# State-space layers followed by top-two routed experts with a shared expert

A Trainium2 kernel in Tile, and a series of changes to it. Each change is traced through the code, then its result is given.

The kernel normalises and modulates eight sequences, runs them through stacked state-space layers in 128-token chunks, routes each token to two experts and adds a shared expert. A Python loop over `t` issues the layers: each turn fills `do` with stage functions, calls them in the sequence of `ORDER`, and advances the `enter` generators that prepare each sequence. The tail of the layers, the router, the shared expert and the first expert tiles are cut into pieces that `arrange` issues by estimated start time, needs and free PSUM banks. Rows are scattered by indirect DMA into `xg`, processed in 256-row tiles, scattered into `yg`, and finally gated and added to `xs[b]`. Tile derives the semaphores and gives out pool slots, so a reader waits for its writer and a first write waits for a free slot.

## The inputs

The reference program's inputs, by name, type and shape:

~~~text
L0_attn_x: float32 [8, 512, 128]
L0_attn_W_in: float32 [4, 128, 776]
L0_attn_conv_w: float32 [4, 512, 4]
L0_attn_conv_b: float32 [4, 512]
L0_attn_dt_bias: float32 [4, 8]
L0_attn_A_log: float32 [4, 8]
L0_attn_D: float32 [4, 8]
L0_attn_gate_norm_w: float32 [4, 256]
L0_attn_W_out: float32 [4, 256, 128]
L0_attn_block_norm_w: float32 [4, 128]
L0_attn_final_norm_w: float32 [128]
L0_ffn_norm_weight: float32 [128]
L0_ffn_router_w: float32 [8, 128]
L0_ffn_sw1: float32 [128, 512]
L0_ffn_sb1: float32 [512]
L0_ffn_sw2: float32 [512, 128]
L0_ffn_sb2: float32 [128]
L0_ffn_ew1: float32 [8, 128, 512]
L0_ffn_eb1: float32 [8, 512]
L0_ffn_ew2: float32 [8, 512, 128]
L0_ffn_eb2: float32 [8, 128]
L0_c: float32 [8, 128]
L0_wmod: float32 [128, 768]
~~~

## The kernel

This version passes the check below. Parts that the changes do not touch are left out, as marked.

~~~python
from contextlib import ExitStack
import concourse.bass as bass
import concourse.tile as tile
from concourse import mybir
from concourse._compat import with_exitstack
from concourse.masks import make_identity
F32 = mybir.dt.float32
I32 = mybir.dt.int32
AF = mybir.ActivationFunctionType
ALU = mybir.AluOpType
AX = mybir.AxisListType
PSUM = bass.MemoryType.PSUM
P = 128
Q = 128
HD = 32
GROUP = 2
TT = 256
LEAD = 4
XB = 5
ROOTS = (1, 3, 3, 3)
SCALES = ("DVE", "DVE", "POOL", "POOL")
LAYERS = ("POOL", "POOL", "ACT", "ACT")
LAGS = (0.0, 0.0, 0.0, 0.0, 0.0, .6, .6, 0.2, 4, 3, 4)
ORDER = (
    "state out scale ssturn rows diff add0 squares silu1 exp mix decay silu0 first fade weigh ss dtturn tap1 mask "
    "bias dt sexp po oscale gram gate log0 log1 power dtcopy turns early next sscopy steps rate sums send turned "
    "square log2 turn srows px tap2 conv add1 log3 log4 tap3 pz"
).split()
LOG1P = (
# ... lines 30 to 67 left out
):
    nc = tc.nc
    B, L, DM = x.shape
    NL, _, NPROJ = W_in.shape
    DI = W_out.shape[1]
    NH = D.shape[1]
    E, _, FH = ew1.shape
    NC = L // Q
    NB = DI // P
    NX = NB + 2
    KT = conv_w.shape[2]
    HB = P // HD
    FK = FH // P
    DT0 = NPROJ - NH
    E1 = E + 1
    T = B * L
    ER = T
    NT = (2 * T + E * (TT - 1)) // TT
    RW = DM + 2
# ... lines 87 to 90 left out
    const = ctx.enter_context(tc.tile_pool(name="const", bufs=1))
    stay = ctx.enter_context(tc.tile_pool(name="stay", bufs=B // 2))
    small = ctx.enter_context(tc.tile_pool(name="small", bufs=4))
    norm = ctx.enter_context(tc.tile_pool(name="norm", bufs=4))
    into = ctx.enter_context(tc.tile_pool(name="into", bufs=3))
    cT = const.tile([P, B], F32, name="cT")
    wm = const.tile([P, 6 * DM], F32, name="wm")
    bw = const.tile([P, NL + 1], F32, name="bw")
    nw = bw[:, NL:]
    gw = const.tile([P, NL, NB], F32, name="gw")
    cw = const.tile([P, NL, NX, KT], F32, name="cw")
    cbias = const.tile([P, NL, NX], F32, name="cbias")
    dtb = const.tile([P, NL, NH], F32, name="dtb")
    negA = const.tile([P, NL, NH], F32, name="negA")
    Dch = const.tile([P, NL, NB], F32, name="Dch")
    fw = const.tile([P, DM], F32, name="fw")
# ... lines 107 to 113 left out
    ident = const.tile([P, P], F32, name="ident")
    make_identity(nc, ident)
    ones = const.tile([P, P], F32, name="ones")
    nc.gpsimd.memset(ones, 1.0)
    upto = const.tile([P, P], F32, name="upto")
# ... lines 119 to 121 left out
    sel = const.tile([P, 2], F32, name="sel")
    nc.gpsimd.tensor_add(sel, ident[:, 0 : P : 2 * HD], ident[:, HD : P : 2 * HD])
    unread = const.tile([P, DM], F32, name="unread")
    mhalf = const.tile([P, 2 * NC], F32, name="mhalf")
    nc.gpsimd.memset(mhalf, -0.5)
    sc = const.tile([P, B], F32, name="sc")
    nc.scalar.activation(sc, cT, AF.Silu)
    scb = const.tile([P, B, P], F32, name="scb")
# ... lines 130 to 150 left out
    def step(gen):
        return gen is not None and next(gen, gen) is not gen
    def finish(gen):
        while step(gen):
            pass
    def rsqrt(dst, src, scale, eps):
        nc.gpsimd.tensor_scalar(dst, src, scale, eps, ALU.mult, ALU.add)
        nc.gpsimd.tensor_tensor(dst, dst, mhalf[:, : dst.shape[1]], ALU.pow)
    def squares(ht, ss):
        for s in range(NC):
            nc.scalar.activation(unread, ht[:, s, :], AF.Square, accum_out=ss[:, s : s + 1])
    def layernorm_mod(xt, scale, shift, ht, name, on_pool):
        st = small.tile([P, NC, 6], F32, tag="st", name=f"st{name}")
        mv = small.tile([P, NC, 2], F32, tag="mv", name=f"mv{name}")
        rs = small.tile([P, NC], F32, tag="rs", name=f"rs{name}")
        off = small.tile([P, G2], F32, tag="poff", name=f"off{name}")[:, :NC]
        for s in range(NC):
            nc.vector.bn_stats(st[:, s, :], xt[:, s, :])
        for s in range(NC):
            nc.vector.bn_aggr(mv[:, s, :], st[:, s, :])
        yield
        rsqrt(rs, mv[:, :, 1], 1.0, 1e-5)
        if on_pool:
            eng = nc.gpsimd
            for s in range(NC):
                eng.tensor_scalar(
                    ht[:, s, :], xt[:, s, :], mv[:, s, 0:1], rs[:, s : s + 1], ALU.subtract, ALU.mult
                )
        else:
            eng = nc.vector
            nc.gpsimd.tensor_mul(off, mv[:, :, 0], rs)
            nc.gpsimd.tensor_scalar_mul(off, off, -1.0)
            yield
            for s in range(NC):
                nc.scalar.activation(
                    ht[:, s, :], xt[:, s, :], AF.Identity, bias=off[:, s : s + 1], scale=rs[:, s : s + 1]
                )
        yield
        eng.tensor_mul(ht, ht, scale.unsqueeze(1).to_broadcast([P, NC, DM]))
        eng.tensor_add(ht, ht, shift.unsqueeze(1).to_broadcast([P, NC, DM]))
        yield
    def rms_transposed(b, eps, wcol, name, bank, pool, on_pool=False):
        ht = hs[b]
        ss = small.tile([P, NC], F32, tag="ss", name=f"ss{name}")
        squares(ht, ss)
        yield
        rs = small.tile([P, NC], F32, tag="rs", name=f"rr{name}")
        rsqrt(rs, ss, 1.0 / DM, eps)
        yield
        hn = norm.tile([P, NC, DM], F32, tag="hn", name=f"hn{name}")
        for s in range(NC):
            if on_pool:
                nc.gpsimd.tensor_scalar_mul(hn[:, s, :], ht[:, s, :], rs[:, s : s + 1])
            else:
                nc.scalar.activation(hn[:, s, :], ht[:, s, :], AF.Copy, scale=rs[:, s : s + 1])
        yield
        pt = bank(f"pt{name}")
        for s in range(NC):
            nc.tensor.transpose(pt[:, s * P : (s + 1) * P], hn[:, s, :], ident)
        hT = pool.tile([P, L], F32, tag="hT", name=f"hT{name}")
        nc.scalar.activation(hT, pt[:, :L], AF.Copy, scale=wcol)
        hTs[b] = hT
    hTs, hp, xp, xs = {}, {}, {}, {}
    G2 = 2 * NC
    fp = ctx.enter_context(tc.tile_pool(name="fp", bufs=1))
    fx = ctx.enter_context(tc.tile_pool(name="fx", bufs=B // 2))
    frow = ctx.enter_context(tc.tile_pool(name="frow", bufs=2))
    f2 = ctx.enter_context(tc.tile_pool(name="f2", bufs=2))
    lists = ctx.enter_context(tc.tile_pool(name="lists", bufs=1, space=bass.MemoryType.DRAM))
    rwT = fp.tile([P, E], F32, name="rwT")
    b1 = fp.tile([P, E1, FK], F32, name="b1")
    b2 = fp.tile([P, DM], F32, name="b2")
    rank = fp.tile([P, E], F32, name="rank")
    below = fp.tile([P, P], F32, name="below")
    base = fp.tile([P, E], F32, name="base")
    tok = fp.tile([P, G2], F32, name="tok")
    blank = fp.tile([P, 2, RW], F32, name="blank")
    taken = [fp.tile([P, E], F32, name="taken0")]
    xg = lists.tile([E * ER + TT, RW], F32, name="xg")
    yg = lists.tile([2 * T + NT * TT, DM], F32, name="yg")
    mods = lists.tile([B, 4, DM], F32, name="mods")
# ... lines 232 to 244 left out
    def prepare_experts(pool):
# ... lines 246 to 248 left out
        mod, mag = (pool.tile([P, NH, Q], F32, tag="dV", name=n)[:, :4, :DM] for n in ("mod", "mag"))
# ... lines 250 to 266 left out
        yield
        nc.sync.dma_start(mods, mod[:B])
        yield
        with nc.allow_non_contiguous_dma(reason="small parameters, laid out once"):
            nc.sync.dma_start(rwT, router_w.rearrange("e d -> d e"))
            nc.sync.dma_start(b1[:, :E, :], eb1.rearrange("e (k p) -> p e k", p=P))
            nc.sync.dma_start(b1[:, E, :], sb1.rearrange("(k p) -> p k", p=P))
        nc.sync.dma_start(b2, sb2.partition_broadcast(P))
        yield
    hTx = {}
    sets = [(b, b + 1) for b in range(0, B, 2)]
    scratch = {"scb": scb.rearrange("p b q -> p (b q)"), "wm": wm}
    def carve(name, *dims):
        n = 1
        for d in dims:
            n *= d
        v, scratch[name] = scratch[name][:, :n], scratch[name][:, n:]
        return v if len(dims) == 1 else v.rearrange("p (a b) -> p a b", b=dims[1])
    def power(v, name, on_pool):
        n = v.shape[1]
        y = small.tile([P, G2], F32, tag="py", name=f"py{name}")[:, :n]
# ... lines 288 to 290 left out
        t = small.tile([P, G2], F32, tag="pt", name=f"pt{name}")[:, :n]
# ... lines 292 to 298 left out
    def one(engine, cost):
        return ((engine, cost),)
    def root(on_pool):
        return one("POOL", 1.75) if on_pool else one("DVE", 2.2)
    def mean_squares(h, eps, name, on_pool):
        n = h.shape[1]
        ss = small.tile([P, G2], F32, tag="pss", name=f"pss{name}")[:, :n]
# ... lines 306 to 310 left out
        v = small.tile([P, G2], F32, tag="pv", name=f"pv{name}")[:, :n]
# ... lines 312 to 314 left out
    def rejoin(g):
# ... lines 316 to 321 left out
        for b in seqs:
            md.append(norm.tile([P, NC, DM], F32, tag="hn", name=f"md{b}"))
# ... lines 324 to 349 left out
        mv = small.tile([P, G2, 2], F32, tag="pmv", name=f"mvF{g}")[:, :n]
        for i in range(len(seqs)):
            yield one("DVE", 1.3), (), None
            st = small.tile([P, NC, 6], F32, tag="st", name=f"stF{g}_{i}")
# ... lines 354 to 358 left out
        v = small.tile([P, G2], F32, tag="pv", name=f"pvL{g}")[:, :n]
# ... lines 360 to 363 left out
        off = small.tile([P, G2], F32, tag="poff", name=f"off{g}")[:, :n]
# ... lines 365 to 385 left out
        rows = [frow.tile([P, G2, RW], F32, tag=f"row{c}", name=f"row{c}_{g}") for c in range(2)]
        for c in range(2):
            nc.scalar.activation(rows[c][:, :, DM + 1], tok[:, :n], AF.Copy, bias=float(c * T + b0 * L))
        for j in range(n):
            if j % 2 == 0:
                yield one("ACT", 0.75), (), None
            nc.scalar.activation(rows[0][:, j, :DM], h[:, j, :], AF.Copy, scale=rs[:, j : j + 1])
        for i, b in enumerate(seqs):
            t = parts[i]
            yield one("PE", 0.5), (), None, ("pt", b), None
            pt = pbank(f"ptF{b}")
            for s in range(NC):
                nc.tensor.transpose(pt[:, s * P : (s + 1) * P], rows[0][:, i * NC + s, :DM], ident)
            yield one("ACT", 0.7), (), None, None, ("pt", b)
            hTx[b] = h[:, t, :].rearrange("p s d -> p (s d)")
            nc.scalar.activation(hTx[b], pt[:, :L], AF.Copy, scale=nw)
            yield one("DVE", 0.75), (), None
            nc.vector.tensor_copy(rows[1][:, t, :DM], rows[0][:, t, :DM])
        yield one("PE", 0.25 * n), (), ("routed", g), ("pr", g), None
        pr = pbank(f"pr{g}")
        for j in range(n):
            nc.tensor.matmul(
                pr[:, j * E : (j + 1) * E],
                hTx[b0 + j // NC][:, j % NC * P : (j % NC + 1) * P],
                rwT,
# ... lines 411 to 413 left out
        def t3(tag):
            return f2.tile([P, G2, E], F32, tag=tag, name=f"{tag}{g}")[:, :n]
        def t2(tag):
            return f2.tile([P, G2], F32, tag=tag, name=f"{tag}{g}")[:, :n]
        def wide(col):
            return col.unsqueeze(2).to_broadcast([P, n, E])
# ... lines 420 to 452 left out
        taken.append(fp.tile([P, E], F32, name=f"taken{g + 1}"))
        nc.vector.tensor_add(taken[g + 1], before[:, n - 1, :], mx[:, n - 1, :])
        yield one("PE", 0.5), (), None, ("pos", g), None
        pp = pbank(f"pos{g}")
        nc.tensor.matmul(pp[:, :m], below, mx.rearrange("p s e -> p (s e)"), start=True, stop=False)
        nc.tensor.matmul(pp[:, :m], ones, before.rearrange("p s e -> p (s e)"), start=False, stop=True)
        yield one("DVE", 2.6), (), ("sorted", g), None, ("pos", g)
        den = t2("den")
        nc.vector.scalar_tensor_tensor(den, m1, 1e-6, m2, ALU.add, ALU.add)
        nc.vector.reciprocal(den, den)
        for c, w in enumerate((m1, m2)):
            nc.vector.tensor_mul(rows[c][:, :, DM], w, den)
        pos = rest
        nc.vector.tensor_add(
            pos, pp[:, :m].rearrange("p (s e) -> p s e", e=E), base.unsqueeze(1).to_broadcast([P, n, E])
        )
        for c, oh in enumerate((oh1, oh2)):
            nc.vector.tensor_mul(oh, oh, pos)
            ix = frow.tile([P, G2], mybir.dt.uint32, tag=f"ix{c}", name=f"ix{c}_{g}")[:, :n]
            at = t2(f"at{c}")
            nc.vector.tensor_reduce(at, oh, AX.X, ALU.add)
            nc.vector.tensor_copy(ix, at)
            for j in range(n):
                scatters.append((g, rows[c][:, j, :], ix[:, j : j + 1]))
    scatters = []
    def send():
        for g, seqs in enumerate(sets):
            for k in range(2 * NC * len(seqs)):
                last = k == 2 * NC * len(seqs) - 1
                yield one("POOL", 1.27), (("sorted", g),), ("sent", g) if last else None
                of, row, ix = scatters.pop(0)
                assert of == g
                i = scatter(xg, row, ix, "rows")
                tc.add_to_no_dep_group(f"rows{g}", i)
    def scatter(to, of, ix, group):
        nc.gpsimd.nop()
        i = nc.gpsimd.indirect_dma_start(
            out=to, out_offset=bass.IndirectOffsetOnAxis(ap=ix, axis=0), in_=of, in_offset=None
        )
        tc.declare_no_dep(i.ins, group=group, reason="the rows that they write are distinct")
        tc.add_to_no_dep_group(group, i.ins)
        return i.ins
    front = ctx.enter_context(ExitStack())
    xbp = front.enter_context(tc.tile_pool(name="xbp", bufs=XB, side="right"))
    psP = front.enter_context(tc.tile_pool(name="psP", bufs=3, space=PSUM))
    wip = front.enter_context(tc.tile_pool(name="wip", bufs=2, side="right"))
    spare, pools, pick = [], {"P": psP}, ["P"]
    def pbank(name):
        pool, tag = pools[pick[0]], "p"
        if spare:
            pool, tag = spare[0]
            spare.append(spare.pop(0))
        return pool.tile([P, 512], F32, tag=tag, name=name)
    accs, w12 = {}, []
    home = {b: g for g, seqs in enumerate(sets) for b in seqs}
    hds, phs, pes = {}, {}, {}
    def shared_products():
        for b in range(B + 1):
            for k in range(FK if b < B else 0):
                yield one("PE", 0.87), (("routed", home[b]), ("weights", 0)), ("ph", b, k), ("ph", b, k), None
                phs[b, k] = ph = pbank(f"phs{b}_{k}")
                nc.tensor.matmul(ph[:, :L], w12[0][:, k * P : (k + 1) * P], hTx[b], start=True, stop=True)
            for s in range(NC if b else 0):
                yield (
                    one("PE", 0.9),
                    (("hidden", b - 1),),
                    ("pe", b - 1) if s == NC - 1 else None,
                    ("pe", b - 1) if s == 0 else None,
                    None,
                )
                if s == 0:
                    hd, pes[b - 1] = hds.pop(b - 1), pbank(f"pes{b - 1}")
                for k in range(FK):
                    nc.tensor.matmul(
                        pes[b - 1][:, s * DM : (s + 1) * DM],
                        hd[:, k, s * P : (s + 1) * P],
                        w12[1][:, k * P : (k + 1) * P],
                        start=(k == 0),
                        stop=(k == FK - 1),
                    )
    def shared_copies():
        for b in range(B + 1):
            for k in range(FK if b < B else 0):
                needs = (("ph", b, k),)
                if k == 0 and b < XB:
                    needs = (("ph", b, k), ("out", (NL * B - XB + b + 1) * NC - 1))
                yield one("ACT", 0.69), needs, ("hidden", b) if k == FK - 1 else None, None, ("ph", b, k)
                if k == 0:
                    hds[b] = xbp.tile([P, NX, L], F32, tag="xbc", name=f"hds{b}")
                ph = phs.pop((b, k))
                nc.scalar.activation(hds[b][:, k, :], ph[:, :L], AF.Relu, bias=b1[:, E, k : k + 1])
            if b:
                yield one("ACT", 0.6), (("pe", b - 1),), None, None, ("pe", b - 1)
                accs[b - 1] = hp[(b - 1) // 2][:, (b - 1) % 2]
                nc.scalar.copy(accs[b - 1].rearrange("p s d -> p (s d)"), pes.pop(b - 1))
    tab, done = {}, []
    def tables(k):
        g, j0, j1 = batches[k]
        n = j1 - j0
        def wide(v):
            return v.unsqueeze(1).to_broadcast([P, n, E])
        def cols(name, *dims):
            return fc.tile([P, *dims], F32, name=f"{name}{k}")
        yield one("PE", 0.3), (("taken", g), ("done", k - 1)), None, ("pn", k), None
        pn = pbank(f"pn{k}")
        nc.tensor.matmul(pn[:, :E], ones, taken[g], start=True, stop=True)
        yield one("DVE", 4.0), (), None, None, ("pn", k)
        full, c, ends, starts, off = cols("full", E, ER // TT), *(cols(v, E) for v in ("c", "ends", "starts", "off"))
        nc.vector.tensor_tensor(
            full, pn[:, :E].unsqueeze(2).to_broadcast([P, E, ER // TT]), ahead[g == len(sets)], ALU.is_gt
        )
        nc.vector.tensor_reduce(c, full, AX.X, ALU.add)
        if k:
            nc.vector.tensor_sub(c, c, done[-1])
        nc.vector.tensor_copy(ends, c)
        for e in range(1, E):
            nc.vector.tensor_add(ends[:, e : e + 1], ends[:, e - 1 : e], c[:, e : e + 1])
        nc.vector.tensor_sub(starts, ends, c)
        if k:
            nc.vector.tensor_sub(off, starts, done[-1])
        else:
            off = starts
        yield one("DVE", 4.5), (), None
        mine, past = cols("mine", n, E), cols("past", n, E)
        nc.vector.tensor_tensor(past, tiles[:, :n], wide(ends), ALU.is_ge)
        nc.vector.tensor_tensor(mine, tiles[:, :n], wide(starts), ALU.is_ge)
        nc.vector.tensor_sub(mine, mine, past)
        at, ex, row = (cols(v, n) for v in ("at", "ex", "row"))
        nc.vector.tensor_reduce(ex, past, AX.X, ALU.add)
        nc.vector.tensor_tensor(past, tiles[:, :n], wide(off), ALU.subtract)
        nc.vector.tensor_mul(past, past, mine)
        nc.vector.tensor_reduce(at, past, AX.X, ALU.add)
        nc.vector.tensor_scalar_mul(row, ex, float(ER))
        nc.vector.scalar_tensor_tensor(row, at, float(TT), row, ALU.mult, ALU.add)
        nc.vector.tensor_scalar_min(ex, ex, float(E - 1))
        tab["to", k] = to = fc.tile([P, 2, n], mybir.dt.int32, name=f"to{k}")
        nc.vector.tensor_copy(to[:1, 0, :], ex[:1])
        nc.vector.tensor_copy(to[:1, 1, :], row[:1])
        tab["b1", k] = bs = cols("bs", n, FK)
        for f in range(FK):
            yield one("DVE", 0.2 + 0.025 * n), (), ("tab", k) if f == FK - 1 else None
            nc.vector.tensor_mul(past, mine, wide(b1[:, :E, f]))
            nc.vector.tensor_reduce(bs[:, :, f], past, AX.X, ALU.add)
        if g < len(sets):
            yield one("DVE", 0.7), (), ("done", k)
            nc.vector.tensor_scalar(off, starts, -1.0, float(n), ALU.mult, ALU.add)
            nc.vector.scalar_tensor_tensor(off, off, 0.0, c, ALU.max, ALU.min)
            done.append(cols("done", E))
            if k:
                nc.vector.tensor_add(done[k], off, done[k - 1])
            else:
                nc.vector.tensor_copy(done[k], off)
    free, when, due, heads = {}, {}, set(), []
    rings, dropped = {"P": (3, [])}, set()
    def advance(h):
        h["next"] = next(h["of"], None)
    def stream(of, lag, serial, gives):
        due.update(gives)
        heads.append(dict(of=of, lag=lag, serial=serial, at=0.0))
        advance(heads[-1])
    def ring_of(take):
        for name in ("T",) if take[0] == "turn" else ("P", "D"):
            if name in rings:
                depth, held = rings[name]
                if len(held) < depth or held[-depth] in dropped:
                    return name
        return None
    def arrange(last):
        while any(h["next"] is not None for h in last):
            best = None
            for h in heads:
                if h["next"] is None:
                    continue
                chain, needs, _, take, _ = (*h["next"], None, None)[:5]
                if any(k in due for k in needs) or take is not None and ring_of(take) is None:
                    continue
                start = max([free.get(chain[0][0], 0.0), h["at"]] + [when.get(k, 0.0) for k in needs])
                if best is None or start + h["lag"] < best[0]:
                    best = start + h["lag"], start, h
            _, at, h = best
            chain, _, gives, take, drop = (*h["next"], None, None)[:5]
            if take is not None:
                pick[0] = ring_of(take)
                rings[pick[0]][1].append(take)
            dropped.add(drop)
            for engine, cost in chain:
                at = max(at, free.get(engine, 0.0)) + cost
                free[engine] = at
            if gives is not None:
# ... lines 642 to 646 left out
    with ExitStack() as actx:
        wp = actx.enter_context(tc.tile_pool(name="wp", bufs=2))
        htp = actx.enter_context(tc.tile_pool(name="htp", bufs=4))
        szp = actx.enter_context(tc.tile_pool(name="szp", bufs=4))
        grp = actx.enter_context(tc.tile_pool(name="grp", bufs=3))
        wk = actx.enter_context(tc.tile_pool(name="wk", bufs=2))
        w3 = actx.enter_context(tc.tile_pool(name="w3", bufs=3))
        df = actx.enter_context(tc.tile_pool(name="df", bufs=6))
        rows = actx.enter_context(tc.tile_pool(name="rows", bufs=3, space=bass.MemoryType.DRAM))
        psX = actx.enter_context(tc.tile_pool(name="psX", bufs=1, space=PSUM))
        psY = actx.enter_context(tc.tile_pool(name="psY", bufs=2, space=PSUM))
        psO = actx.enter_context(tc.tile_pool(name="psO", bufs=2, space=PSUM))
        U = NL * B
        NI = U * NC
# ... lines 661 to 667 left out
        def load_weights(l):
            Wi[l] = wip.tile([P, NPROJ], F32, tag="Wi", name=f"Wi{l}")
            nc.sync.dma_start(Wi[l], W_in[l])
            Wo[l] = wp.tile([P, NB, DM], F32, tag="Wo", name=f"Wo{l}")
            nc.sync.dma_start(Wo[l], W_out[l].rearrange("(k p) m -> p k m", p=P))
        def scale_weights(l):
            dg[l] = wp.tile([P, NB, P], F32, tag="dg", name=f"dg{l}")
            for k in range(NB):
                nc.gpsimd.tensor_scalar_mul(Wo[l][:, k, :], Wo[l][:, k, :], gw[:, l, k : k + 1])
                nc.gpsimd.tensor_scalar_mul(dg[l][:, k, :], ident, Dch[:, l, k : k + 1])
        def load_x(b):
            if b % 2 == 0:
                xp[b // 2] = fx.tile([P, 2, NC, DM], F32, tag="x", name=f"x{b}")
                hp[b // 2] = stay.tile([P, 2, NC, DM], F32, tag="h", name=f"h{b}")
            xs[b] = xp[b // 2][:, b % 2]
            nc.sync.dma_start(xs[b], x[b].rearrange("(s p) d -> p s d", p=P))
        def enter(b):
            xt = xs[b]
            yield
            pm = pbank(f"pmA{b}")
            nc.tensor.matmul(pm[:, : 2 * DM], scb[:, b, :], wm[:, : 2 * DM], start=True, stop=True)
            md = into.tile([P, 2, DM], F32, tag="md", name=f"mdA{b}")
            nc.scalar.copy(md[:, 0, :], pm[:, :DM])
            nc.scalar.activation(md[:, 1, :], pm[:, DM : 2 * DM], AF.Copy, bias=1.0)
            hs[b] = ht = hp[b // 2][:, b % 2]
            idle = 0 < b < 5
            yield from layernorm_mod(xt, md[:, 1, :], md[:, 0, :], ht, f"A{b}", idle)
            yield from rms_transposed(b, 1e-5, bw[:, 0:1], f"A{b}", pbank, htp, on_pool=idle)
            hT[b] = hTs.pop(b)
        def renorm_squares(u):
            ss[u] = small.tile([P, NC], F32, tag="ss", name=f"ss_{u}")
            squares(hs[u % B], ss[u])
        def renorm_rate(u):
            rss[u] = small.tile([P, NC], F32, tag="rs", name=f"rr_{u}")
            rsqrt(rss[u], ss.pop(u), 1.0 / DM, 1e-5)
        def renorm_scale(u):
            hns[u] = norm.tile([P, NC, DM], F32, tag="hn", name=f"hn_{u}")
            rs = rss.pop(u)
            for s in range(NC):
                nc.scalar.activation(hns[u][:, s, :], hs[u % B][:, s, :], AF.Copy, scale=rs[:, s : s + 1])
        def renorm_turn(u):
# ... lines 709 to 713 left out
            hT[u + B] = htp.tile([P, L], F32, tag="hT", name=f"hT_{u}")
            nc.scalar.activation(hT[u + B], pt[:, :L], AF.Copy, scale=bw[:, l : l + 1])
        def project_x(v, k):
            l = v // B
            px[v, k] = pbank(f"px{v}_{k}")
            c0 = DI + k * P
            nc.tensor.matmul(px[v, k][:, :L], Wi[l][:, c0 : c0 + P], hT[v], start=True, stop=True)
        def project_z(v, k):
            l = v // B
            pz[v, k] = pbank(f"pz{v}_{k}")
            nc.tensor.matmul(pz[v, k][:, :L], Wi[l][:, k * P : (k + 1) * P], hT[v], start=True, stop=True)
        def conv_first(v, k):
            l = v // B
            if k == 0:
                xbc[v] = xbp.tile([P, NX, L], F32, tag="xbc", name=f"xbc{v}")
            nc.scalar.activation(
                xbc[v][:, k, :],
                px[v, k][:, :L],
                AF.Identity,
                bias=cbias[:, l, k : k + 1],
                scale=cw[:, l, k, KT - 1 : KT],
            )
# ... lines 736 to 745 left out
        def silu(v, half):
            if half == 0:
                sz[v] = szp.tile([P, NB, L], F32, tag="sz", name=f"sz{v}")
            ks = slice(half * NX // 2, (half + 1) * NX // 2)
            nc.scalar.activation(xbc[v][:, ks, :], xbc[v][:, ks, :], AF.Silu)
            nc.scalar.activation(sz[v][:, half, :], pz.pop((v, half))[:, :L], AF.Silu)
# ... lines 752 to 776 left out
        def dt_rows_out(v):
            r = pdr[v]
            pdr[v] = wk.tile([P, Q], F32, tag="pdr", name=f"pdr{v}", bufs=1)
            nc.scalar.copy(pdr[v], r)
        def turn_dt(v):
            pp = last_po[0][:, 260 : 260 + P]
            nc.tensor.transpose(pp, pdr.pop(v), ident)
            pdt[v] = pp.rearrange("p (s h) -> p s h", h=HD)[:, :, HD - NH :]
        def dt_bias_add(v):
            l = v // B
            g, bi = divmod(v, GROUP)
            if bi == 0:
                vs[g] = grp.tile([P, GROUP, n], F32, tag="v", name=f"v{g}", bufs=2)
# ... lines 790 to 794 left out
        def softplus_exp(g):
            us[g] = u = grp.tile([P, GROUP * n], F32, tag="u", name=f"u{g}", bufs=2)
            nc.scalar.activation(u, vs[g].rearrange("p g n -> p (g n)"), AF.Abs)
            nc.scalar.activation(u, u, AF.Exp, scale=-1.0)
        def softplus_log(g, to, ks):
            u, m = us[g], GROUP * n
            for k in ks:
                if k == len(LOG1P) - 1:
                    nc.vector.tensor_scalar_mul(to, u, LOG1P[k])
                else:
                    nc.vector.scalar_tensor_tensor(to, ts[g], LOG1P[k], u, ALU.add, ALU.mult)
                ts[g] = to
        def softplus_end(g):
# ... lines 808 to 812 left out
            aa[g] = grp.tile([P, m], F32, tag="a", name=f"a{g}", bufs=2)
# ... lines 814 to 818 left out
            dts[g] = grp.tile([P, 2, m], F32, tag="dt", name=f"dt{g}")
            nc.vector.tensor_copy(dts[g][:, 0, :], u)
        def temp(g):
            return last_po[0][:, 400 : 400 + GROUP * n]
        def softplus_log_ab(g):
            softplus_log(g, temp(g), range(8, -1, -1))
        def softplus_all(g):
            softplus_log(g, pbank(f"sp{g}")[:, : GROUP * n], range(8, -1, -1))
            softplus_end(g)
# ... lines 828 to 834 left out
        def sums_b(g):
            m = GROUP * n
            pc = pcs.pop(g)
            cums[g] = grp.tile([P, m], F32, tag="cum", name=f"cum{g}")
            nc.vector.tensor_copy(cums[g], pc[:, :m])
            edec[g] = ed = grp.tile([P, 2, m], F32, tag="edec", name=f"edec{g}")
            nc.vector.tensor_tensor(ed[:, 0, :], pc[:, m : 2 * m], cums[g], ALU.subtract)
            ct = wk.tile([P, 2, Q], F32, tag="ct", name=f"ct{g}", bufs=1)
# ... lines 843 to 846 left out
            crow[g] = rows.tile([2, m, Q], F32, tag="crow", name=f"crow{g}")
# ... lines 848 to 852 left out
        def where(i):
            u, s = divmod(i, NC)
            g, bi = divmod(u, GROUP)
            return u, s, g, bi * n + s * NH
        def decay_rows(i):
            u, s, g, h0 = where(i)
            dV[i] = df.tile([P, NH, Q], F32, tag="dV", name=f"dV{i}")
            nc.sync.dma_start(dV[i], crow[g][0, h0 : h0 + NH, :].partition_broadcast(P))
            if s == 1:
                ecum[u] = wk.tile([P, NB, NC - 1, Q], F32, tag="ecum", name=f"ecum{u}")
# ... lines 863 to 869 left out
        def whole(i):
            return NH if i < NI - LEAD * NC + 3 else NH // 2
# ... lines 872 to 896 left out
        def item_slice(i):
            s = i % NC
            return slice(s * Q, (s + 1) * Q)
        def ptx(i):
            if i not in px3:
                px3[i] = psX.tile([P, 512], F32, tag="x", name=f"ptx{i}")
            return px3[i]
# ... lines 904 to 912 left out
        def transposed(i):
            pt = turned.pop(i)
            xTs[i] = w3.tile([P, DI + P], F32, tag="xT", name=f"xT{i}")
            nc.scalar.copy(xTs[i][:, : pt.shape[1]], pt)
        def weigh(i):
# ... lines 918 to 920 left out
            xds[i] = w3.tile([P, 2, NH, HD], F32, tag="xd", name=f"xd{i}")
# ... lines 922 to 925 left out
            )
        def gram(i):
            u, s, g, h0 = where(i)
            t = item_slice(i)
            pg[i] = ptx(i + 1)[:, DI + P :]
            nc.tensor.matmul(pg[i], xbc[u][:, NB, t], xbc[u][:, NB + 1, t], start=True, stop=True)
        def mix(i):
            Ms[i] = dV.pop(i)
            nc.vector.tensor_mul(Ms[i], Ms[i], pg.pop(i).unsqueeze(1).to_broadcast([P, NH, Q]))
        def state_out(i):
            u, s, g, h0 = where(i)
            t = item_slice(i)
            py[i] = psY.tile([P, 2 * NB, Q], F32, tag="y", name=f"py{i}")
# ... lines 939 to 958 left out
        def state_decay(i):
# ... lines 960 to 962 left out
            st[i] = wk.tile([P, DI], F32, tag="st", name=f"st{i}")
# ... lines 964 to 969 left out
        def state_fade(i):
            u, s, g, h0 = where(i)
            if s:
                nc.vector.tensor_mul(py[i][:, :NB, :], py[i][:, :NB, :], ecum[u][:, :, s - 1, :])
# ... lines 974 to 1006 left out
        def gate(i):
            u, s, g, h0 = where(i)
            gs[i] = wk.tile([P, NB, Q], F32, tag="g", name=f"g{i}")
            nc.vector.tensor_mul(gs[i], py.pop(i)[:, :NB, :], sz[u][:, :, item_slice(i)])
        def square(i):
            sqs[i] = wk.tile([P, NB, Q], F32, tag="sq", name=f"sq{i}", bufs=3)
            nc.scalar.activation(sqs[i], gs[i], AF.Square)
        def square_sums(i):
            if i % 2:
                full = py[i + 1] if i + 1 in py else psY.tile([P, 2 * NB, Q], F32, tag="y", name=f"pn{i}")
# ... lines 1017 to 1027 left out
        def square_sums_out(i):
            if i % 2:
                pnS[i] = wk.tile([P, Q], F32, tag="pn", name=f"pnS{i}", bufs=1)
                nc.scalar.copy(pnS[i], pns.pop(i))
        def square_sums_turn(i):
            if i % 2:
                nc.tensor.matmul(po[i // 2][:, 2 * DM : 2 * DM + 2], pnS.pop(i), sel, start=True, stop=True)
        def project_out(i):
# ... lines 1036 to 1038 left out
            if c == 0:
                po[i // 2] = psO.tile([P, 512], F32, tag="o", name=f"po{i}")
# ... lines 1041 to 1046 left out
        def out_scale(i):
            if i % 2:
                rs = small.tile([P, 2], F32, tag="rg", name=f"rg{i}")
                nc.vector.tensor_scalar(rs, po[i // 2][:, 2 * DM : 2 * DM + 2], 1.0 / DI, 1e-5, ALU.mult, ALU.add)
                po[i // 2] = po[i // 2], rs
        def out_power(i):
            if i % 2:
                rs = po[i // 2][1]
                nc.gpsimd.tensor_tensor(rs, rs, mhalf[:, 0:2], ALU.pow)
# ... lines 1056 to 1063 left out
        def item(i):
            return 0 <= i < NI
        def unit(v):
            return 0 <= v < U
# ... lines 1068 to 1073 left out
        def stage(kind, p):
# ... lines 1075 to 1079 left out
            if kind == "end" and at == 0 and 2 < g <= U // GROUP:
                softplus_end(g - 1)
        def early(p):
            for g in range(first):
                at = p - GROUP * NC * g
                if g >= 2 and at == 7:
                    softplus_log_ab(g)
                if g < 2 and at == 8:
                    softplus_all(g)
        fixed = actx.enter_context(ExitStack())
        fixed.enter_context(tc.manual_schedule())
        gens = {}
        def steps():
            for key in list(gens):
                if not step(gens[key]):
                    del gens[key]
        EARLY = 9
        three = ((psP, "p"), (psY, "y"), (psO, "o"))
        spare.extend((*three, *three, three[0]))
        TAIL = NI - NC * LEAD
        for t in range(-NC * LEAD - EARLY, TAIL):
# ... lines 1101 to 1112 left out
            vc, jc = divmod(p - 1, NC)
            if (p + 2 * NC) % (NC * B) == 0 and unit(p // NC + 2):
                load_weights((p // NC + 2) // B)
            if p % (NC * B) == NC and unit(v):
                scale_weights(v // B)
            if p == NC:
                nc.scalar.activation(negA, negA, AF.Exp)
                nc.scalar.mul(negA, negA, -1.0)
            if (p + EARLY) % NC == 0 and 0 <= (p + EARLY) // NC < B:
                gens[(p + EARLY) // NC] = enter((p + EARLY) // NC)
            u, s = divmod(t, NC)
            def later(w):
                return unit(w) and w + B < U
            do = {}
            def on(when, **fns):
                if when:
                    do.update(fns)
            on(item(t + 4), rows=lambda: decay_rows(t + 4))
            on(j == 3 and unit(v - 1), silu1=lambda: silu(v - 1, 1))
            on(j == 2 and unit(v - 1), silu0=lambda: silu(v - 1, 0))
# ... lines 1133 to 1169 left out
            on(True, sexp=lambda: stage("exp", p), early=lambda: early(p), send=lambda: stage("end", p))
            on(True, srows=lambda: stage("rows", p))
            g, at = divmod(p, GROUP * NC)
            if at in (5, 7) and first <= g < U // GROUP:
                for k in range(4 if at == 5 else 5):
                    on(True, **{f"log{k}": lambda k=k: softplus_log(g, temp(g), ((8 if at == 5 else 4) - k,))})
            on(unit(v), px=lambda: project_x(v, j), conv=lambda: conv_first(v, j))
            on(j in (1, 2) and unit(v - 1), pz=lambda: project_z(v - 1, j - 1))
            for name in ORDER:
                if name in do:
                    do[name]()
        last = U - 1
        lanes = {e: [] for e in ("PE", "DVE", "ACT", "POOL")}
        def piece(chain, fn, needs=(), gives=None, take=None, drop=None):
            lanes[chain[0][0]].append((chain, needs, gives, take, drop, fn))
        def expert_weights():
            for k, w in enumerate((sw1, sw2.rearrange("(k p) o -> p k o", p=P))):
                w12.append(wip.tile([P, NPROJ], F32, tag="Wi", name=f"ws{k}")[:, :FH])
                dst = w12[k] if k == 0 else w12[k].rearrange("p (k o) -> p k o", o=DM)
                nc.sync.dma_start(dst, w)
        def taps():
            for d in range(1, KT):
                conv_tap(last, NX - 1, d)
# ... lines 1193 to 1272 left out
        def lane(pieces):
            for *head, fn in pieces:
                yield tuple(head)
                fn()
# ... lines 1277 to 1291 left out
    fc = ctx.enter_context(tc.tile_pool(name="fc", bufs=1))
    fh = ctx.enter_context(tc.tile_pool(name="fh", bufs=2))
    fw3_bufs = 4
    fw3 = ctx.enter_context(tc.tile_pool(name="fw3", bufs=fw3_bufs))
    psT = ctx.enter_context(tc.tile_pool(name="psT", bufs=2, space=PSUM))
    psD = ctx.enter_context(tc.tile_pool(name="psD", bufs=3, space=PSUM))
    pools["D"], rings["D"] = psD, (3, [])
    rings["T"] = (2, [])
    ahead = [fc.tile([P, E, ER // TT], F32, name=f"ahead{k}") for k in range(2)]
    tiles = fc.tile([P, NT, E], F32, name="tiles")
    for k in range(2):
        nc.gpsimd.iota(ahead[k], pattern=[[0, E], [TT, ER // TT]], base=0 if k else TT - 1, channel_multiplier=0, **exact)
    nc.gpsimd.iota(tiles, pattern=[[1, NT], [0, E]], base=0, channel_multiplier=0, **exact)
    gbs = {}
    fgb = ctx.enter_context(tc.tile_pool(name="fgb", bufs=B))
    def fold(b):
        gbs[b] = fgb.tile([P, DM], F32, tag="gb", name=f"gb{b}")
        nc.sync.dma_start(gbs[b], mods[b, 3].partition_broadcast(P))
        yield
        nc.vector.tensor_add(accs[b], accs[b], b2.unsqueeze(1).to_broadcast([P, NC, DM]))
        yield
        nc.vector.tensor_mul(accs[b], accs[b], gbs[b].unsqueeze(1).to_broadcast([P, NC, DM]))
        yield
        nc.vector.tensor_add(xs[b], xs[b], accs[b])
    xts, w1x, w2x, b2x, rows_in, hdx, pts, pxs, ys = ({} for _ in range(9))
    def stage_of(j):
        for k, (g, j0, j1) in enumerate(batches):
            if j < j1:
                return k, g, j - j0
    def fetch(j):
# ... lines 1322 to 1325 left out
        w1x[j] = fw3.tile([P, FH], F32, tag="w1", name=f"w1_{j}")
        nc.sync.dma_start(w1x[j], ew1[bass.ds(e, 1)].rearrange("o d h -> d (o h)"))
        w2x[j] = fw3.tile([P, FK, DM], F32, tag="w2", name=f"w2_{j}")
        nc.sync.dma_start(w2x[j], ew2[bass.ds(e, 1)].rearrange("o (k p) d -> p (o k) d", p=P))
        b2x[j] = fw3.tile([P, DM], F32, tag="b2", name=f"b2_{j}")
        nc.sync.dma_start(b2x[j], eb2[bass.ds(e, 1)].rearrange("o d -> (o d)").partition_broadcast(P))
        def rest():
            rows_in[j] = fw3.tile([P, 2, RW], F32, tag="rows", name=f"rows{j}")
# ... lines 1334 to 1338 left out
    def turn(j):
        pts[j] = pt = psT.tile([P, 2, P], F32, tag="t", name=f"pt{j}")
        for s in range(2):
            nc.tensor.transpose(pt[:, s, :], rows_in[j][:, s, :DM], ident)
    def turned_copy(j):
        xts[j] = fh.tile([P, TT], F32, tag="xt", name=f"xt{j}")
        nc.scalar.activation(xts[j], pts.pop(j).rearrange("p s t -> p (s t)"), AF.Copy, scale=nw)
    def hidden_product(j, half):
        if half == 0:
            hdx[j] = fh.tile([P, FK, TT], F32, tag="hd", name=f"hd{j}")
# ... lines 1349 to 1370 left out
    def weigh_results(j):
        rows, pe = rows_in.pop(j), pts.pop(("pe", j))
        ix = fh.tile([P, 2], mybir.dt.uint32, tag="ix", name=f"ix_{j}")
        own = fh.tile([P, 2], F32, tag="own", name=f"own{j}")
        nc.vector.tensor_scalar(own, rows[:, :, DM + 1], float(2 * T), float(j * TT), ALU.is_ge, ALU.mult)
        nc.vector.tensor_add(ix, own, rows[:, :, DM + 1])
        y = fh.tile([P, 2, DM], F32, tag="y", name=f"y{j}")
# ... lines 1378 to 1381 left out
    def send_results(j):
        y, ix = ys.pop(j)
        for s in range(2):
            scatter(yg, y[:, s, :], ix[:, s : s + 1], "results")
# ... lines 1386 to 1393 left out
    def early_products():
        def turned(j):
            if j < J0:
                yield one("PE", 0.45), (("rows", j),), ("pt", j), ("turn", j), None
                turn(j)
        def hid(j):
            for half in range(2 if j < J0 else 0):
                yield one("PE", 0.95), (("xt", j),), ("tph", j, half), ("phx", j, half), None
                hidden_product(j, half)
# ... lines 1403 to 1417 left out
    def early_results():
        for j in range(J0):
            yield one("DVE", 1.4), (("tpe", j), *((("out", "y", j - 2),) if j > 1 else ())), ("y", j), None, ("pex", j)
            weigh_results(j)
    def early_sends():
        for j in range(J0):
            yield one("POOL", 2.6), (("y", j),), ("out", "y", j)
            send_results(j)
# ... lines 1426 to 1439 left out
    def hidden(j):
        pick[0] = "P"
        for half in range(2):
            hidden_product(j, half)
            hidden_relu(j, half)
    with tc.manual_schedule():
# ... lines 1446 to 1470 left out
        for b in range(B):
            both = xbp.tile([P, NX, L], F32, tag="xbc", name=f"y{b}") if b % 2 == 0 else both
            for c, (eng, y) in enumerate(((nc.sync, y1), (nc.scalar, y2))):
                y[b] = both[:, 2 * (b % 2) + c, :]
                r = c * T + b * L
                eng.dma_start(
                    y[b].rearrange("p (s d) -> p s d", d=DM),
                    yg[r : r + L, :].rearrange("(p s) d -> p s d", s=NC),
                )
        for b in range(B):
            sum2 = pbank(f"sum{b}")
            nc.tensor.matmul(sum2, ident, y1[b], start=True, stop=False)
            nc.tensor.matmul(sum2, ident, y2[b], start=False, stop=True)
            y = y1[b].rearrange("p (s d) -> p s d", d=DM)
            nc.vector.tensor_mul(
                y, sum2.rearrange("p (s d) -> p s d", d=DM), gbs[b].unsqueeze(1).to_broadcast([P, NC, DM])
            )
            nc.vector.tensor_add(xs[b], xs[b], y)
            nc.sync.dma_start(out[b].rearrange("(s p) d -> p s d", p=P), xs[b])
_INS = [
    "L0_attn_x",
# ... lines 1492 to 1514 left out
def kernel(**inputs):
# ... lines 1516 to 1522 left out
    for name in _INS:
        a = _np.ascontiguousarray(inputs[name])
        arrays[f"in_{name}_dram"] = a
        args.append(
            nc.dram_tensor(f"in_{name}_dram", a.shape, _mybir.dt.from_np(a.dtype), kind="ExternalInput").ap()
        )
    shape = inputs["L0_attn_x"].shape
    args.append(nc.dram_tensor("out_0_dram", shape, _mybir.dt.float32, kind="ExternalOutput").ap())
# ... lines 1531 to 1535 left out
~~~

## The check

Each version is built for the chip and then run in the instruction-level simulator with its race detector on. The run must end, and the outputs must be finite and agree with the reference within bounds. A version can fail by a data race (a PSUM bank conflict among them), a semaphore race, a deadlock, NaN or inf, wrong values, a read of memory that it has not written, or a refusal by the build. The simulator fills memory that was never written with NaN and refuses most reads of bytes that still belong to an earlier tile. Tile gives a tile its slot at its first write; tiles of one tag take their slots in the order in which the code first writes them, while other ready work may be reordered; a deadlock over slots is found when the kernel is built.

## Change 1, to the kernel above

This one passes the check and is taken as given; a later change starts from it.

~~~diff
--- before.py
+++ after.py
@@ -21,10 +21,17 @@
 SCALES = ("DVE", "DVE", "POOL", "POOL")
 LAYERS = ("POOL", "POOL", "ACT", "ACT")
 LAGS = (0.0, 0.0, 0.0, 0.0, 0.0, .6, .6, 0.2, 4, 3, 4)
+ENTRIES = ("AVV", "PVA", "PPA", "APP", "PPV", "AVV", "AVP", "AVA")
+FIRST = (-9, -7, -2, -1, 4, 11, 15, 17)
 ORDER = (
     "state out scale ssturn rows diff add0 squares silu1 exp mix decay silu0 first fade weigh ss dtturn tap1 mask "
     "bias dt sexp po oscale gram gate log0 log1 power dtcopy turns early next sscopy steps rate sums send turned "
     "square log2 turn srows px tap2 conv add1 log3 log4 tap3 pz"
+).split()
+ORDER0 = (
+    "out state ss dtturn add0 rows first bias dt gate scale square gram squares weigh diff decay ssturn silu1 mix "
+    "exp silu0 turns sexp mask early po send log0 oscale tap1 sscopy log1 fade dtcopy rate power turned log2 sums "
+    "px next steps conv tap2 add1 log3 pz turn srows tap3 log4"
 ).split()
 LOG1P = (
     0.99999997,
@@ -159,7 +166,7 @@
     def squares(ht, ss):
         for s in range(NC):
             nc.scalar.activation(unread, ht[:, s, :], AF.Square, accum_out=ss[:, s : s + 1])
-    def layernorm_mod(xt, scale, shift, ht, name, on_pool):
+    def layernorm_mod(xt, scale, shift, ht, name, way):
         st = small.tile([P, NC, 6], F32, tag="st", name=f"st{name}")
         mv = small.tile([P, NC, 2], F32, tag="mv", name=f"mv{name}")
         rs = small.tile([P, NC], F32, tag="rs", name=f"rs{name}")
@@ -170,14 +177,12 @@
             nc.vector.bn_aggr(mv[:, s, :], st[:, s, :])
         yield
         rsqrt(rs, mv[:, :, 1], 1.0, 1e-5)
-        if on_pool:
-            eng = nc.gpsimd
+        if way[0] == "P":
             for s in range(NC):
-                eng.tensor_scalar(
+                nc.gpsimd.tensor_scalar(
                     ht[:, s, :], xt[:, s, :], mv[:, s, 0:1], rs[:, s : s + 1], ALU.subtract, ALU.mult
                 )
         else:
-            eng = nc.vector
             nc.gpsimd.tensor_mul(off, mv[:, :, 0], rs)
             nc.gpsimd.tensor_scalar_mul(off, off, -1.0)
             yield
@@ -186,10 +191,11 @@
                     ht[:, s, :], xt[:, s, :], AF.Identity, bias=off[:, s : s + 1], scale=rs[:, s : s + 1]
                 )
         yield
+        eng = nc.gpsimd if way[1] == "P" else nc.vector
         eng.tensor_mul(ht, ht, scale.unsqueeze(1).to_broadcast([P, NC, DM]))
         eng.tensor_add(ht, ht, shift.unsqueeze(1).to_broadcast([P, NC, DM]))
         yield
-    def rms_transposed(b, eps, wcol, name, bank, pool, on_pool=False):
+    def rms_transposed(b, eps, wcol, name, bank, pool, way):
         ht = hs[b]
         ss = small.tile([P, NC], F32, tag="ss", name=f"ss{name}")
         squares(ht, ss)
@@ -199,8 +205,10 @@
         yield
         hn = norm.tile([P, NC, DM], F32, tag="hn", name=f"hn{name}")
         for s in range(NC):
-            if on_pool:
+            if way == "P":
                 nc.gpsimd.tensor_scalar_mul(hn[:, s, :], ht[:, s, :], rs[:, s : s + 1])
+            elif way == "V":
+                nc.vector.tensor_scalar_mul(hn[:, s, :], ht[:, s, :], rs[:, s : s + 1])
             else:
                 nc.scalar.activation(hn[:, s, :], ht[:, s, :], AF.Copy, scale=rs[:, s : s + 1])
         yield
@@ -690,9 +698,9 @@
             nc.scalar.copy(md[:, 0, :], pm[:, :DM])
             nc.scalar.activation(md[:, 1, :], pm[:, DM : 2 * DM], AF.Copy, bias=1.0)
             hs[b] = ht = hp[b // 2][:, b % 2]
-            idle = 0 < b < 5
-            yield from layernorm_mod(xt, md[:, 1, :], md[:, 0, :], ht, f"A{b}", idle)
-            yield from rms_transposed(b, 1e-5, bw[:, 0:1], f"A{b}", pbank, htp, on_pool=idle)
+            way = ENTRIES[b]
+            yield from layernorm_mod(xt, md[:, 1, :], md[:, 0, :], ht, f"A{b}", way)
+            yield from rms_transposed(b, 1e-5, bw[:, 0:1], f"A{b}", pbank, htp, way[2])
             hT[b] = hTs.pop(b)
         def renorm_squares(u):
             ss[u] = small.tile([P, NC], F32, tag="ss", name=f"ss_{u}")
@@ -1118,8 +1126,9 @@
             if p == NC:
                 nc.scalar.activation(negA, negA, AF.Exp)
                 nc.scalar.mul(negA, negA, -1.0)
-            if (p + EARLY) % NC == 0 and 0 <= (p + EARLY) // NC < B:
-                gens[(p + EARLY) // NC] = enter((p + EARLY) // NC)
+            for b in range(B):
+                if p == FIRST[b]:
+                    gens[b] = enter(b)
             u, s = divmod(t, NC)
             def later(w):
                 return unit(w) and w + B < U
@@ -1175,7 +1184,7 @@
                     on(True, **{f"log{k}": lambda k=k: softplus_log(g, temp(g), ((8 if at == 5 else 4) - k,))})
             on(unit(v), px=lambda: project_x(v, j), conv=lambda: conv_first(v, j))
             on(j in (1, 2) and unit(v - 1), pz=lambda: project_z(v - 1, j - 1))
-            for name in ORDER:
+            for name in ORDER if t >= 0 else ORDER0:
                 if name in do:
                     do[name]()
         last = U - 1
~~~

## Change 2, on top of change 1

~~~diff
--- before.py
+++ after.py
@@ -227,7 +227,7 @@
     lists = ctx.enter_context(tc.tile_pool(name="lists", bufs=1, space=bass.MemoryType.DRAM))
     rwT = fp.tile([P, E], F32, name="rwT")
     b1 = fp.tile([P, E1, FK], F32, name="b1")
-    b2 = fp.tile([P, DM], F32, name="b2")
+    b2 = fp.tile([P, 1], F32, name="b2")
     rank = fp.tile([P, E], F32, name="rank")
     below = fp.tile([P, P], F32, name="below")
     base = fp.tile([P, E], F32, name="base")
@@ -279,7 +279,7 @@
             nc.sync.dma_start(rwT, router_w.rearrange("e d -> d e"))
             nc.sync.dma_start(b1[:, :E, :], eb1.rearrange("e (k p) -> p e k", p=P))
             nc.sync.dma_start(b1[:, E, :], sb1.rearrange("(k p) -> p k", p=P))
-        nc.sync.dma_start(b2, sb2.partition_broadcast(P))
+        nc.sync.dma_start(b2, sb2.rearrange("(p o) -> p o", o=1))
         yield
     hTx = {}
     sets = [(b, b + 1) for b in range(0, B, 2)]
@@ -520,24 +520,23 @@
                 yield one("PE", 0.87), (("routed", home[b]), ("weights", 0)), ("ph", b, k), ("ph", b, k), None
                 phs[b, k] = ph = pbank(f"phs{b}_{k}")
                 nc.tensor.matmul(ph[:, :L], w12[0][:, k * P : (k + 1) * P], hTx[b], start=True, stop=True)
-            for s in range(NC if b else 0):
+            for k in range(FK if b else 0):
                 yield (
                     one("PE", 0.9),
                     (("hidden", b - 1),),
-                    ("pe", b - 1) if s == NC - 1 else None,
-                    ("pe", b - 1) if s == 0 else None,
+                    ("pe", b - 1) if k == FK - 1 else None,
+                    ("pe", b - 1) if k == 0 else None,
                     None,
                 )
-                if s == 0:
+                if k == 0:
                     hd, pes[b - 1] = hds.pop(b - 1), pbank(f"pes{b - 1}")
-                for k in range(FK):
-                    nc.tensor.matmul(
-                        pes[b - 1][:, s * DM : (s + 1) * DM],
-                        hd[:, k, s * P : (s + 1) * P],
-                        w12[1][:, k * P : (k + 1) * P],
-                        start=(k == 0),
-                        stop=(k == FK - 1),
-                    )
+                nc.tensor.matmul(
+                    pes[b - 1][:, :L],
+                    w12[1][:, k * P : (k + 1) * P],
+                    hd[:, k, :],
+                    start=(k == 0),
+                    stop=(k == FK - 1),
+                )
     def shared_copies():
         for b in range(B + 1):
             for k in range(FK if b < B else 0):
@@ -551,8 +550,8 @@
                 nc.scalar.activation(hds[b][:, k, :], ph[:, :L], AF.Relu, bias=b1[:, E, k : k + 1])
             if b:
                 yield one("ACT", 0.6), (("pe", b - 1),), None, None, ("pe", b - 1)
-                accs[b - 1] = hp[(b - 1) // 2][:, (b - 1) % 2]
-                nc.scalar.copy(accs[b - 1].rearrange("p s d -> p (s d)"), pes.pop(b - 1))
+                accs[b - 1] = hp[(b - 1) // 2][:, (b - 1) % 2].rearrange("p s d -> p (s d)")
+                nc.scalar.activation(accs[b - 1], pes.pop(b - 1), AF.Identity, bias=b2)
     tab, done = {}, []
     def tables(k):
         g, j0, j1 = batches[k]
@@ -1126,9 +1125,8 @@
             if p == NC:
                 nc.scalar.activation(negA, negA, AF.Exp)
                 nc.scalar.mul(negA, negA, -1.0)
-            for b in range(B):
-                if p == FIRST[b]:
-                    gens[b] = enter(b)
+            if (p + EARLY) % NC == 0 and 0 <= (p + EARLY) // NC < B:
+                gens[(p + EARLY) // NC] = enter((p + EARLY) // NC)
             u, s = divmod(t, NC)
             def later(w):
                 return unit(w) and w + B < U
@@ -1184,7 +1182,7 @@
                     on(True, **{f"log{k}": lambda k=k: softplus_log(g, temp(g), ((8 if at == 5 else 4) - k,))})
             on(unit(v), px=lambda: project_x(v, j), conv=lambda: conv_first(v, j))
             on(j in (1, 2) and unit(v - 1), pz=lambda: project_z(v - 1, j - 1))
-            for name in ORDER if t >= 0 else ORDER0:
+            for name in ORDER:
                 if name in do:
                     do[name]()
         last = U - 1
@@ -1317,11 +1315,6 @@
         gbs[b] = fgb.tile([P, DM], F32, tag="gb", name=f"gb{b}")
         nc.sync.dma_start(gbs[b], mods[b, 3].partition_broadcast(P))
         yield
-        nc.vector.tensor_add(accs[b], accs[b], b2.unsqueeze(1).to_broadcast([P, NC, DM]))
-        yield
-        nc.vector.tensor_mul(accs[b], accs[b], gbs[b].unsqueeze(1).to_broadcast([P, NC, DM]))
-        yield
-        nc.vector.tensor_add(xs[b], xs[b], accs[b])
     xts, w1x, w2x, b2x, rows_in, hdx, pts, pxs, ys = ({} for _ in range(9))
     def stage_of(j):
         for k, (g, j0, j1) in enumerate(batches):
@@ -1486,10 +1479,21 @@
                     y[b].rearrange("p (s d) -> p s d", d=DM),
                     yg[r : r + L, :].rearrange("(p s) d -> p s d", s=NC),
                 )
+        sums = {}
+        def shared_rows(b):
+            sums[b] = pbank(f"sum{b}")
+            for s in range(NC):
+                nc.tensor.matmul(
+                    sums[b][:, s * DM : (s + 1) * DM], accs[b][:, s * P : (s + 1) * P], ident, start=(s == 0), stop=False
+                )
+        for b in range(2):
+            shared_rows(b)
         for b in range(B):
-            sum2 = pbank(f"sum{b}")
-            nc.tensor.matmul(sum2, ident, y1[b], start=True, stop=False)
+            sum2 = sums[b]
+            nc.tensor.matmul(sum2, ident, y1[b], start=False, stop=False)
             nc.tensor.matmul(sum2, ident, y2[b], start=False, stop=True)
+            if b + 2 < B:
+                shared_rows(b + 2)
             y = y1[b].rearrange("p (s d) -> p s d", d=DM)
             nc.vector.tensor_mul(
                 y, sum2.rearrange("p (s d) -> p s d", d=DM), gbs[b].unsqueeze(1).to_broadcast([P, NC, DM])
~~~

The change computes the shared expert's output with features on partitions, adds `b2` as an activation bias, and turns it into `sums[b]` by matmuls with `ident` instead of folding it into `xs[b]`. Two things are to be checked: whether `start=(s == 0)` leaves every column of `sums[b]` holding all three terms, and whether the `pbank` slots cover the `sums` tiles live at once.

`accs[b]` now holds features on partitions, with column s*128+p for the token at partition p of block s. `shared_rows` multiplies each 128-column block by `ident`, which yields tokens on partitions in columns `s * DM : (s + 1) * DM`. By the Trainium skill's page "PSUM — Partial Sum Buffer", the first matmul's start clears the written bits of the whole bank, and a later matmul overwrites where a bit is clear and adds where it is set. Block 0 clears and writes 128 columns; blocks 1 to 3 find clear bits and overwrite theirs. All 512 bits are then set, so `y1[b]` and `y2[b]` both add. `b2` entered per feature in the activation, and `gbs[b]` multiplies all three terms.

Each `sums` tile is 512 fp32, one 2 KiB bank, and `psP` and `psD` have `bufs=3` each. Two tiles precede the loop; turn b issues tile b+2, so b, b+1 and b+2 make three. Tile b+3 follows turn b's `nc.vector.tensor_mul`, whose inputs no later tile feeds, so its slot returns. The restored starts of `enter(b)`, p = -9 + 4b, end with `ENTRIES` at -1, 2, 6, 11, 14, 19, 23, 27, each ahead of `project_x(b, 0)` at p = 4b.

Verdict: it passes the check.

Result: the version passed the check.

## Change 3, to the kernel above

~~~diff
--- before.py
+++ after.py
@@ -219,7 +219,7 @@
     lists = ctx.enter_context(tc.tile_pool(name="lists", bufs=1, space=bass.MemoryType.DRAM))
     rwT = fp.tile([P, E], F32, name="rwT")
     b1 = fp.tile([P, E1, FK], F32, name="b1")
-    b2 = fp.tile([P, DM], F32, name="b2")
+    b2 = fp.tile([P, 1], F32, name="b2")
     rank = fp.tile([P, E], F32, name="rank")
     below = fp.tile([P, P], F32, name="below")
     base = fp.tile([P, E], F32, name="base")
@@ -271,7 +271,7 @@
             nc.sync.dma_start(rwT, router_w.rearrange("e d -> d e"))
             nc.sync.dma_start(b1[:, :E, :], eb1.rearrange("e (k p) -> p e k", p=P))
             nc.sync.dma_start(b1[:, E, :], sb1.rearrange("(k p) -> p k", p=P))
-        nc.sync.dma_start(b2, sb2.partition_broadcast(P))
+        nc.sync.dma_start(b2, sb2.rearrange("(p o) -> p o", o=1))
         yield
     hTx = {}
     sets = [(b, b + 1) for b in range(0, B, 2)]
~~~

The change makes `b2` a one-column tile and loads `sb2` into it with one element per partition, where a copy of the whole vector went to every partition. Two things are to be checked: whether the view `b2.unsqueeze(1).to_broadcast([P, NC, DM])` in `fold` adds `sb2[d]` to column `d` of each row of `accs[b]`, and whether the new DMA writes every element of `b2` that is read.

`shared_products` passes `hd[:, k, s * P : (s + 1) * P]` as the stationary operand and `w12[1][:, k * P : (k + 1) * P]` as the moving one, so `pes` has tokens on partitions and features in columns. `shared_copies` keeps that layout in `accs[b]`, shape [P, NC, DM]. In `fold`, `b2.unsqueeze(1)` is now [P, 1, 1], and `to_broadcast([P, NC, DM])` repeats its single element over all 4 times 128 positions of a partition. Partition p therefore receives `sb2[p]` in every column, where column d of each token is due `sb2[d]`. A token's place in its block picks one bias for all its features.

`sb2.rearrange("(p o) -> p o", o=1)` supplies 128 elements, one for each partition, so the DMA fills the whole of `b2` and nothing unwritten is read. The add runs on finite numbers that, except in column p of partition p, belong to other features. `fold` then multiplies by `gbs[b]` and adds the product to `xs[b]`, which is stored to `out[b]`, so every sequence carries the misplaced bias.

Verdict: it gives wrong values.

Result: the version gave wrong values.

~~~text
output 0 (8, 512, 128): relative error 1.119e-01 (under 2e-2 is asked for); farthest at (5, 216, 67): -1.2585461139678955 for -1.609595775604248
~~~

## Change 4, on top of change 2

~~~diff
--- before.py
+++ after.py
@@ -1125,8 +1125,9 @@
             if p == NC:
                 nc.scalar.activation(negA, negA, AF.Exp)
                 nc.scalar.mul(negA, negA, -1.0)
-            if (p + EARLY) % NC == 0 and 0 <= (p + EARLY) // NC < B:
-                gens[(p + EARLY) // NC] = enter((p + EARLY) // NC)
+            for b in range(B):
+                if p == FIRST[b]:
+                    gens[b] = enter(b)
             u, s = divmod(t, NC)
             def later(w):
                 return unit(w) and w + B < U
@@ -1182,7 +1183,7 @@
                     on(True, **{f"log{k}": lambda k=k: softplus_log(g, temp(g), ((8 if at == 5 else 4) - k,))})
             on(unit(v), px=lambda: project_x(v, j), conv=lambda: conv_first(v, j))
             on(j in (1, 2) and unit(v - 1), pz=lambda: project_z(v - 1, j - 1))
-            for name in ORDER:
+            for name in ORDER if t >= 0 else ORDER0:
                 if name in do:
                     do[name]()
         last = U - 1
@@ -1315,6 +1316,11 @@
         gbs[b] = fgb.tile([P, DM], F32, tag="gb", name=f"gb{b}")
         nc.sync.dma_start(gbs[b], mods[b, 3].partition_broadcast(P))
         yield
+        nc.vector.tensor_add(accs[b], accs[b], b2.unsqueeze(1).to_broadcast([P, NC, DM]))
+        yield
+        nc.vector.tensor_mul(accs[b], accs[b], gbs[b].unsqueeze(1).to_broadcast([P, NC, DM]))
+        yield
+        nc.vector.tensor_add(xs[b], xs[b], accs[b])
     xts, w1x, w2x, b2x, rows_in, hdx, pts, pxs, ys = ({} for _ in range(9))
     def stage_of(j):
         for k, (g, j0, j1) in enumerate(batches):
@@ -1479,21 +1485,10 @@
                     y[b].rearrange("p (s d) -> p s d", d=DM),
                     yg[r : r + L, :].rearrange("(p s) d -> p s d", s=NC),
                 )
-        sums = {}
-        def shared_rows(b):
-            sums[b] = pbank(f"sum{b}")
-            for s in range(NC):
-                nc.tensor.matmul(
-                    sums[b][:, s * DM : (s + 1) * DM], accs[b][:, s * P : (s + 1) * P], ident, start=(s == 0), stop=False
-                )
-        for b in range(2):
-            shared_rows(b)
         for b in range(B):
-            sum2 = sums[b]
-            nc.tensor.matmul(sum2, ident, y1[b], start=False, stop=False)
+            sum2 = pbank(f"sum{b}")
+            nc.tensor.matmul(sum2, ident, y1[b], start=True, stop=False)
             nc.tensor.matmul(sum2, ident, y2[b], start=False, stop=True)
-            if b + 2 < B:
-                shared_rows(b + 2)
             y = y1[b].rearrange("p (s d) -> p s d", d=DM)
             nc.vector.tensor_mul(
                 y, sum2.rearrange("p (s d) -> p s d", d=DM), gbs[b].unsqueeze(1).to_broadcast([P, NC, DM])
~~~

The change restores the bias, scale and add steps of `fold`, drops `shared_rows` from the final sum, and brings back `FIRST` and `ORDER0`, while `shared_products` and `shared_copies` stay as they are. Two things are to be checked: whether the shapes of `accs[b]`, the broadcast operands and `xs[b]` agree in `fold`, and whether `accs[b]` holds tokens and features in the layout of `xs[b]`.

`shared_copies` sets `accs[b]` to the view `rearrange("p s d -> p (s d)")`, shape [P, 512]. The broadcasts of `b2` and `gbs[b]`, and `xs[b]` too, are [P, 4, 128]. The ranks differ, yet each side has 512 elements on a partition, and taken in order column s*128+d meets position [s, d].

The contents do not match. `shared_products` has `w12[1][:, k * P : (k + 1) * P]` stationary and `hd[:, k, :]` moving, so partition p of `accs[b]` is feature p and its columns are the 512 tokens. `load_x` fills `xs[b]` through "(s p) d -> p s d": partition p is a token and its columns are features. `nc.vector.tensor_add(xs[b], xs[b], accs[b])` thus adds, at token (s, p) and feature d, the shared result of token (s, d) and feature p. The scale by `gbs[b]` takes a token's index for a feature's.

The bias is also counted twice, by `bias=b2` and by the first add of `fold`; that error reaches `xs[b]` only inside the transposed term. The final sum now holds `y1[b]` and `y2[b]` alone, so the shared term arrives in the wrong place wherever d differs from p.

Verdict: it gives wrong values.

Result: the version gave wrong values.

~~~text
output 0 (8, 512, 128): relative error 3.077e-01 (under 2e-2 is asked for); farthest at (2, 67, 87): 2.154294490814209 for 0.6592697501182556
~~~
